# A change to a kernel

A Trainium2 kernel in raw Bass. Each change is traced through the code before it is run; then its result is given, and at the end why.

## The inputs

From the reference program:

~~~python
kernel_name = 'mk_flamingo_gated_d2_seqx_r4_4ac92a'
~~~

The reference program's inputs, by name, type and shape:

~~~text
x: float32 [8, 256, 256]
ctx_1024: float32 [8, 120, 256]
mask_Bx1xS2_bk0: bool [8, 1, 120]
mask_SxS2_fk0: float32 [256, 120]
mask_BxS2_bf0: bool [8, 120]
g_xattn: float32 [2]
g_ffn: float32 [2]
L0_xattn_Wq: float32 [256, 256]
L0_xattn_bq: float32 [256]
L0_xattn_Wk: float32 [256, 256]
L0_xattn_bk: float32 [256]
L0_xattn_Wv: float32 [256, 256]
L0_xattn_bv: float32 [256]
L0_xattn_Wo: float32 [256, 256]
L0_xattn_bo: float32 [256]
L0_ffn_Wq: float32 [16, 64, 256]
L0_ffn_Wk: float32 [16, 64, 256]
L0_ffn_Wv: float32 [8, 64, 256]
L0_ffn_Ws: float32 [16, 8, 256]
L0_ffn_Wd: float32 [16, 8, 256]
L0_ffn_Wo: float32 [8, 256, 64]
L1_xattn_W_q: float32 [256, 256]
L1_xattn_b_q: float32 [256]
L1_xattn_W_k: float32 [256, 256]
L1_xattn_b_k: float32 [256]
L1_xattn_W_v: float32 [256, 256]
L1_xattn_b_v: float32 [256]
L1_xattn_W_o: float32 [256, 256]
L1_xattn_b_o: float32 [256]
L1_ffn_Wg: float32 [256, 12]
L1_ffn_Wup: float32 [12, 256, 1024]
L1_ffn_bup: float32 [12, 1024]
L1_ffn_Wdown: float32 [12, 1024, 256]
L1_ffn_bdown: float32 [12, 256]
~~~

## The kernel

This version passes the check below. Parts that the changes do not touch are left out, as marked.

~~~python
from contextlib import ExitStack
import numpy as np
import concourse.bass as bass
from concourse import mybir
from concourse.alu_op_type import AluOpType as ALU
ACT = mybir.ActivationFunctionType
AX_X = mybir.AxisListType.X
F32 = mybir.dt.float32
F16 = mybir.dt.float16
I32 = mybir.dt.int32
U8 = mybir.dt.uint8
P = 128
SPLIT = 64.0
UNSPLIT = 1.0 / SPLIT ** 2
# ... lines 15 to 20 left out
B, SQ, D = 8, 256, 256
SK = 120
H = 16
DK = D // H
DH = 64
E0 = 8
E1, TOP1, HID = 12, 3, 1024
TILES = B * SQ // P
TPB = SQ // P
C = D // P
class Chain:
    def __init__(self, eng, sem, per=0, turn=0):
        self.eng, self.sem, self.base, self.per, self.n = eng, sem, turn * per, per, 0
# ... lines 34 to 36 left out
    def __call__(self, instruction):
        self.count(instruction)
        self.eng.wait_ge(self.sem, self.base + self.n)
    def close(self):
        assert self.n == self.per, (self.n, self.per)
def bcast(ap, n):
    return ap.unsqueeze(2).to_broadcast([ap.shape[0], ap.shape[1], n])
# ... lines 44 to 46 left out
    last = None
# ... lines 48 to 50 left out
        last = pe.matmul(out, lhs[1], rhs[0], start=False, stop=(n == len(terms) - 1))
# ... lines 52 to 56 left out
    for _ in range(NEWTON_STEPS):
# ... lines 58 to 72 left out
SETUP_BANKS = 4
STRAIGHT_AFTER = 11
def setup_stage(nc, a, s):
    with ExitStack() as ctx:
        sb = lambda name, shape, dt=F32: ctx.enter_context(nc.sbuf_tensor(name, shape, dt))
        sem = lambda name: ctx.enter_context(nc.semaphore(name))
# ... lines 79 to 84 left out
        rows = sb("bias_rows", [8, P])
# ... lines 86 to 88 left out
        ps = ctx.enter_context(nc.psum_tensor("setup_psum", [P, SETUP_BANKS + 1, 512], F32))
        x_loaded = [sem(f"x_loaded{i}") for i in range(2)]
# ... lines 91 to 95 left out
        block = ctx.enter_context(nc.Block())
# ... lines 97 to 116 left out
        def _(sp):
            x = a["x"].rearrange("b (t p) d -> p (b t) d", p=P)
            n = TILES // 2
            for i in range(2):
                sp.dma_start(s.x[:, n * i:n * i + n, :], x[:, n * i:n * i + n, :]).then_inc(x_loaded[i], 16)
            for n, k in enumerate(("Wq", "Wk", "Wv", "Wo")):
                sp.dma_start(raw0[n][:], a["L0_xattn_" + k].rearrange("(c p) o -> p c o", p=P)).then_inc(w_loaded[6], 16)
            sp.dma_start(rawwg[:], a["L1_ffn_Wg"].rearrange("(c p) o -> p c o", p=P)).then_inc(w_loaded[7], 16)
            sp.wait_ge(w_loaded[6], 64)
        @block.scalar
        def _(act):
# ... lines 128 to 136 left out
            for g, (_, dst, _) in enumerate(groups):
                act.wait_ge(transposed, g + 1)
                act.activation(flat(dst[0]), ps[:, g % SETUP_BANKS, :], ACT.Copy, scale=SPLIT).then_inc(hi_made, 1)
# ... lines 140 to 146 left out
            act.activation(s.tg[:], gates[:], ACT.Tanh).then_inc(act_step, 1)
        @block.gpsimd
        def _(pool):
            chain = Chain(pool, pool_step)
            chain(pool.memset(s.ident[:], 0.0))
            pool.affine_select(out=s.ident[:], in_=s.ident[:], compare_op=ALU.not_equal, fill=1.0, base=0,
                               pattern=[[-1, P]], channel_multiplier=1).then_inc(ident_made, 1)
# ... lines 154 to 159 left out
            for n, k in enumerate(("L0_xattn_bq", "L0_xattn_bk", "L1_xattn_b_q", "L1_xattn_b_k")):
                pool.dma_start(rows[2 * n:2 * n + 2, :], b2(k)).then_inc(small_loaded, 16)
# ... lines 162 to 172 left out
        def _(pe):
            pe.wait_ge(ident_made, 1)
            for g, (src, _, load) in enumerate(groups):
                pe.wait_ge(w_loaded[load], 16 * (4, 1, 1, 1, 2, 2)[load])
                if g >= SETUP_BANKS:
                    pe.wait_ge(bank_done, g - SETUP_BANKS + 1)
                for j in range(4):
                    last = pe.transpose(ps[:, g % SETUP_BANKS, j * P:(j + 1) * P], src[j], s.ident[:])
                last.then_inc(transposed, 1)
            pe.wait_ge(small_loaded, 16 * SMALL_LOADS)
            pe.transpose(ps[:, SETUP_BANKS, 0:8], rows[:], s.ident[0:8, 0:8])
            pe.transpose(ps[:, SETUP_BANKS, 8:8 + E1 * 8], rowsu[:], s.ident[0:E1 * 8, 0:E1 * 8]).then_inc(transposed, 1)
        @block.vector
        def _(dve):
# ... lines 187 to 189 left out
            for g, (_, dst, _) in enumerate(groups):
                if g < TILES:
                    if g % (TILES // 2) == 0:
                        dve.wait_ge(x_loaded[g // (TILES // 2)], 16)
# ... lines 194 to 212 left out
def run_slots(eng, slot, drains):
# ... lines 214 to 234 left out
def xattn_stage(nc, a, s, layer):
    t = f"x{layer}_"
    w = (s.w0, s.w1)[layer]
    with ExitStack() as ctx:
        sb = lambda name, shape, dt=F32: ctx.enter_context(nc.sbuf_tensor(t + name, shape, dt))
        sem = lambda name: ctx.enter_context(nc.semaphore(t + name))
# ... lines 241 to 243 left out
        xn = two("xn", [P, TPB, D])
        xt = two("xt", [P, 2, C, SQ], F16)
# ... lines 246 to 253 left out
        add = two("add", [P, TPB, SK])
# ... lines 255 to 257 left out
        mx = two("mx", [P, HG])
        pr = two("pr", [P, HG, SK])
        pt = two("pt", [SK, 2, HG, P], F16)
# ... lines 261 to 267 stand in the diff
        PT = lambda u: ps[0:SK, 4 + u % 2, :].rearrange("p (h q) -> p h q", h=HG)
        O = lambda ti: ps[:, 6 + ti, 0:H * (DK + 1)].rearrange("p (h d) -> p h d", h=H)
        loaded = [sem("loaded0"), sem("loaded1")]
# ... lines 271 to 288 left out
        ones_set = sem("ones_set")
        rows_zeroed = sem("rows_zeroed") if layer == 1 else None
        front_step, core_step, back_step = sem("front_step"), sem("core_step"), sem("back_step")
        block = ctx.enter_context(nc.Block())
# ... lines 293 to 298 left out
        def _(sp):
            masks = (a["mask_Bx1xS2_bk0"].rearrange("b o k -> b (o k)"), a["mask_BxS2_bf0"])[layer]
            with sp.Fori(0, B // 2) as i:
                for par in range(2):
                    b = 2 * i + par
                    sp.wait_ge(load_free, b + 1)
# ... lines 305 to 311 stand in the diff
        def _(pool):
            chain = Chain(pool, ones_set)
            for par in range(2):
# ... lines 315 to 320 stand in the diff
                    pool.wait_ge(s_max, 2 + n + 1)
                    pool.tensor_tensor(sc[u % 2][:], sc[u % 2][:], bcast(mx[u % 2][:], SK),
                                       ALU.subtract).then_inc(shifted, 1)
        @block.scalar
        def _(act):
            act.sem_inc(p_ready, 2)
            def evacuate(b, par, j):
                act.wait_ge(front_ready, XA_FRONT * b + j + 1)
                if j == XN_T:
                    ins = act.activation(xt[par][:, 0].rearrange("p c q -> p (c q)"), front, ACT.Copy, scale=SPLIT)
                elif j == CTX_T:
                    ins = act.activation(ct[par][:, 0].rearrange("p c k -> p (c k)"), front[:, 0:C * SK], ACT.Copy, scale=SPLIT)
                else:
                    dst, n, col = (qf[par], SQ, 4 * layer) if j == Q_T else (kf[par], SK, 4 * layer + 2)
                    outs = (dst, qt[par][:, 0]) if j == Q_T else (dst,)
                    for to in outs:
                        for m in range(C):
                            ins = act.activation(to[:, m, :], front[:, m * n:(m + 1) * n], ACT.Identity,
                                                 bias=s.bqk[:, col + m:col + m + 1], scale=1.0 / SPLIT)
                ins.then_inc(act_front, 1)
            def spread_keys(b, par, part):
                if part == 0:
                    act.wait_ge(front_done, XA_FRONT_CREDIT + XA_FRONT * b + K_T + 1)
                for h in range(HG * part, HG * part + HG):
                    ins = act.activation(km[par][:].rearrange("p l m h k -> p (l m) h k")[:, :, h, :],
                                         ks[par][:].rearrange("p l m k -> p (l m) k"), ACT.Copy, scale=s.head_of[:, h:h + 1])
                ins.then_inc(km_ready, 1)
# ... lines 348 to 365 left out
            def slot(b, half, par):
                for u in range(XA_UNITS):
                    earlier(b, par, u, XA_LAG - 1, pt_part)
                    if has_next(b) and u - 1 in XA_ACT:
                        evacuate(b + 1, 1 - par, u - 1)
                    if within(b, 1, B + 1):
                        if u == 0:
                            back_hi(b - 1, 0)
                        if u == 4:
                            back_hi(b - 1, 1)
                    if within(b, 0):
                        exps(b, u)
                    if has_next(b) and u in (5, 6):
                        spread_keys(b + 1, 1 - par, u - 5)
            run_slots(act, slot, 1)
        @block.tensor
        def _(pe):
# ... lines 383 to 406 left out
            def score(b, par, u):
# ... lines 408 to 411 left out
                matmul3(pe, S(u), [(pair(qt[par], m, ti * P, P),
                                    tuple(km[par][:, hl, m, h0:h0 + HG, :] for hl in range(2)))]).then_inc(s_ready, 1)
# ... lines 414 to 444 left out
            pe.wait_ge(ones_set, 4)
            score(0, 0, 0)
            score(0, 0, 1)
            def slot(b, half, par):
                for u in range(XA_UNITS):
                    earlier(b, par, u, 1, transposes)
                    if within(b, 0) and u + 2 < XA_UNITS:
                        score(b, par, u + 2)
                    elif has_next(b) and u + 2 >= XA_UNITS:
                        score(b + 1, 1 - par, u + 2 - XA_UNITS)
                    earlier(b, par, u, XA_LAG, times_v)
                    if has_next(b) and u < XA_FRONT:
                        project(b + 1, half + par, 1 - par, u)
                    if within(b, 1, B + 1):
                        if u == 0:
                            back_product(b - 1, 0)
                        if u == 3:
                            back_transposes(b - 1, 1)
                        if u == 4:
                            back_product(b - 1, 1)
                    if u == 7 and within(b, 0):
                        back_transposes(b, 0)
            run_slots(pe, slot, 1)
        @block.vector
        def _(dve):
# ... lines 470 to 477 left out
            def normalised_x(b, par):
                for ti in range(TPB):
                    tile = bass.ds(TPB * b + ti, 1)
                    ins = dve.tensor_scalar(xn[par][:, ti, :], s.x[:, tile, :], s.mv[:, tile, 0], s.rstd[:, tile],
                                            ALU.subtract, ALU.mult)
                ins.then_inc(xn_ready, 1)
# ... lines 484 to 524 left out
            def soft(b, par, u, chain):
# ... lines 526 to 530 left out
                dve.tensor_reduce(mx[u % 2][:], sc[u % 2][:], AX_X, ALU.max).then_inc(s_max, 1)
# ... lines 532 to 536 left out
            def normalise(b, par, ti, chain):
# ... lines 538 to 541 left out
                dve.tensor_tensor(cn[:, ti, :].rearrange("p (h d) -> p h d", h=H), O(ti)[:, :, 0:DK],
                                  bcast(rs[:, ti, :], DK), ALU.mult).then_inc(o_done, 1)
# ... lines 544 to 547 left out
            def update(b, ti, chain):
                j = BACK * b + 2 * ti + 1
                dve.wait_ge(back_ready, j + 1)
                dve.scalar_tensor_tensor(s.xs[:].unsqueeze(1), back[:, 0:D].unsqueeze(1), s.tgu[:, layer:layer + 1],
                                         s.x[:, bass.ds(TPB * b + ti, 1), :], ALU.mult, ALU.add).then_inc(back_done, 1)
# ... lines 553 to 561 left out
            def slot(b, half, par):
# ... lines 563 to 607 left out
GATES = 2 * H
VW = DH + 1
SPREAD = 4
GT = GROUPS // TPB
def at_head(h):
    return h % H8, h // H8
def ffn_stage(nc, a, s):
# ... lines 615 to 620 left out
    with ExitStack() as ctx:
        sb = lambda name, shape, dt=F32: ctx.enter_context(nc.sbuf_tensor(t + name, shape, dt))
        sem = lambda name: ctx.enter_context(nc.semaphore(t + name))
        two = lambda name, shape, dt=F32: [sb(f"{name}{i}", shape, dt) for i in range(2)]
        xn = two("xn", [P, TPB, D])
        xt = two("xt", [P, 2, C, SQ], F16)
# ... lines 627 to 629 left out
        work, hit = sb("work", [P, TPB * GATES, E0]), sb("hit", [P, TPB * GATES, E0])
        sel = sb("sel", [P, TPB, 2, H, E0])
        top = sb("top", [P, 2, TPB * GATES])
# ... lines 633 to 653 left out
        ps = ctx.enter_context(nc.psum_tensor(t + "ps", [P, 8, 512], F32))
        front, back = ps[:, 0, :], ps[:, 1, :]
        S = lambda h: ps[:, 2 + h % 2, :].rearrange("p (t k) -> p t k", t=TPB)
# ... lines 657 to 684 left out
        block = ctx.enter_context(nc.Block())
# ... lines 686 to 755 left out
            def slot(b, half, par):
                if within(b, 1, B + 1):
                    mask_back(b - 1, 1 - par)
                if has_next(b):
                    values_out(b + 1)
                if within(b, 1, B + 1):
                    for ti in range(TPB):
                        heads_out(b - 1, ti)
                if has_next(b):
                    values_back(b + 1)
                if within(b, 1, B + 1):
                    for ti in range(TPB):
                        heads_back(b - 1, ti)
                if has_next(b):
                    mixes_out(b + 1, 1 - par)
                    mixes_back(b + 1)
                    for ti in range(TPB):
                        head_values(b + 1, 1 - par, ti)
# ... lines 774 to 802 left out
        def _(act):
# ... lines 804 to 809 left out
            def evacuate(b, par, j):
# ... lines 811 to 823 left out
                elif what == F_Q:
                    ins = act.activation(qt[par][:, 0, 2 * r:2 * r + 2, :].rearrange("p m q -> p (m q)"), front,
                                         ACT.Copy, scale=UNSPLIT)
                elif what == F_K:
                    ins = act.activation(kt[par][:, 0, 2 * r:2 * r + 2, :].rearrange("p m q -> p (m q)"), front,
                                         ACT.Copy, scale=UNSPLIT / DH ** 0.5)
                else:
                    if r % 2 == 0 and within(b, 1):
                        act.wait_ge(v_out[r // 2], 16 * b)
                    rows = v_row[:, SPREAD * r:SPREAD * r + SPREAD].rearrange("p g x c -> p (g x) c")
                    ins = act.activation(rows[:, :, 0:DH], front.rearrange("p (g d) -> p g d", d=DH), ACT.Copy, scale=1.0 / SPLIT)
                ins.then_inc(act_front, 1)
            def exps(b, h):
# ... lines 837 to 839 left out
                for ti in range(TPB):
                    ins = act.activation(pr[h % 2][:, ti, :], S(h)[:, ti, :], ACT.Exp, bias=nb[h % 2][:, ti:ti + 1])
# ... lines 842 to 847 left out
            def back_hi(b, ti):
                act.wait_ge(back_ready, BACK * b + 2 * ti + 1)
                act.wait_ge(back_done, BACK * b + 2 * ti + 2)
                act.activation(zt[:, ti, 0].rearrange("p c q -> p (c q)"), back, ACT.Copy).then_inc(act_back, 1)
# ... lines 852 to 854 left out
            def slot(b, half, par):
                for h in range(H):
                    if h == 0 and within(b, 1):
                        evacuate(b, par, FF_FRONT - 1)
                    earlier(b, par, h, FF_LAG - 1, pt_part)
                    if has_next(b) and h >= 1:
                        evacuate(b + 1, 1 - par, h - 1)
                    if within(b, 1, B + 1):
                        for ti in range(TPB):
                            if h == HEADS_STEPS[ti]:
                                heads_hi(b - 1, ti)
                        for ti in range(TPB):
                            if h == SPLIT_STEPS[ti]:
                                back_hi(b - 1, ti)
                    if within(b, 0):
                        exps(b, h)
            run_slots(act, slot, 1)
        @block.tensor
        def _(pe):
# ... lines 874 to 876 left out
            def score(b, par, h):
# ... lines 878 to 880 left out
                rows = slice(DH * (h % 2), DH * (h % 2) + DH)
# ... lines 882 to 961 left out
            def slot(b, half, par):
                for h in range(H):
                    earlier(b, par, h, 1, transposes)
                    earlier(b, par, h, FF_LAG, times_v)
                    if has_next(b):
                        project(b + 1, 1 - par, h)
                    if within(b, 0) and h + 2 < H:
                        score(b, par, h + 2)
                    elif has_next(b) and h + 2 >= H:
                        score(b + 1, 1 - par, h + 2 - H)
                    if within(b, 1, B + 1):
                        for ti in range(TPB):
                            if h == MIX_STEPS[ti]:
                                mixed_back(b - 1, ti)
                        for ti in range(TPB):
                            if h == PRODUCT_STEPS[ti]:
                                back_product(b - 1, ti)
            run_slots(pe, slot, 1)
        @block.vector
        def _(dve):
# ... lines 982 to 985 left out
            def gate_choice(part, chain):
                chosen = sel[:].rearrange("p t v h e -> p (t v h) e")
# ... lines 988 to 1003 left out
                else:
# ... lines 1005 to 1007 left out
                    dve.scalar_tensor_tensor(mix[:], mix[:], SPLIT, sel[:, :, 0], ALU.mult, ALU.mult).then_inc(gates_ready, 1)
            def evacuate(b, par, j):
# ... lines 1010 to 1014 left out
                if what == F_XN:
                    ins = dve.scalar_tensor_tensor(xt[par][:, 1].rearrange("p c q -> p (c q)"), front, SPLIT,
                                                   xt[par][:, 0].rearrange("p c q -> p (c q)"), ALU.mult, ALU.subtract)
                elif what == F_PV:
                    ins = dve.scalar_tensor_tensor(pv_row[:, r, :, DH:2 * DH], front.rearrange("p (e d) -> p e d", e=E0), 1.0 / SPLIT,
                                                   pv_row[:, r, :, 0:DH], ALU.mult, ALU.subtract)
                elif what in (F_Q, F_K):
                    to, scale = (qt[par], UNSPLIT) if what == F_Q else (kt[par], UNSPLIT / DH ** 0.5)
                    m = slice(2 * r, 2 * r + 2)
                    ins = dve.scalar_tensor_tensor(to[:, 1, m, :].rearrange("p m q -> p (m q)"), front, scale,
                                                   to[:, 0, m, :].rearrange("p m q -> p (m q)"), ALU.mult, ALU.subtract)
                else:
                    rows = v_row[:, SPREAD * r:SPREAD * r + SPREAD].rearrange("p g x c -> p (g x) c")
                    ins = dve.scalar_tensor_tensor(rows[:, :, VW:VW + DH], front.rearrange("p (g d) -> p g d", d=DH), 1.0 / SPLIT,
                                                   rows[:, :, 0:DH], ALU.mult, ALU.subtract)
                ins.then_inc(front_done, 1)
            def normalised_x(b, par):
                for ti in range(TPB):
                    tile = bass.ds(TPB * b + ti, 1)
                    ins = dve.tensor_scalar(xn[par][:, ti, :], s.x[:, tile, :], s.mv[:, tile, 0], s.rstd[:, tile],
                                            ALU.subtract, ALU.mult)
                ins.then_inc(xn_ready, 1)
# ... lines 1037 to 1062 left out
            def maxima(b, h):
                dve.wait_ge(s_ready, H * b + h + 1)
                dve.wait_ge(p_ready, H * b + h + 1)
                dve.tensor_reduce(nb[h % 2][:], S(h), AX_X, ALU.max, negate=True).then_inc(s_max, 1)
# ... lines 1067 to 1084 left out
            def update(b, ti):
# ... lines 1086 to 1088 left out
                dve.scalar_tensor_tensor(s.xs[:].unsqueeze(1), back[:, 0:D].unsqueeze(1), s.tgu[:, 2:3],
                                         s.x[:, bass.ds(TPB * b + ti, 1), :], ALU.mult, ALU.add).then_inc(back_done, 1)
# ... lines 1091 to 1103 left out
            def slot(b, half, par):
# ... lines 1105 to 1147 left out
FF_FRONT_LINKS = 14
UPDATE_LINKS = 4
M = HID // P
BT = TPB * P
# ... lines 1152 to 1166 stand in the diff
    with eng.Fori(1, LAST_TURN) as i:
        slot(2 * i + 1, 1, i)
        slot(2 * i + 2, 0, i + 1)
    for j in range(2 * LAST_TURN + 1, NB):
# ... lines 1171 to 1184 stand in the diff
            two = lambda name, shape, dt=F32: [buf(f"{name}{i}", shape, dt) for i in range(2)]
            uraw, draw = two("uraw", [P, C, HID]), two("draw", [P, M, D])
            us, dsp = two("us", [P, 2, C, HID], F16), two("ds", [P, 2, M, D], F16)
            xg = two("xg", [P, TPB, D])
            xt = two("xt", [P, 2, C, BT], F16)
# ... lines 1190 to 1198 stand in the diff
        self.uraw, self.draw, self.us, self.dsp, self.bue = uraw, draw, us, dsp, bue
        self.u_loaded = [sem(f"u_loaded{i}") for i in range(2)]
        self.d_loaded = [sem(f"d_loaded{i}") for i in range(2)]
        self.up_hi, self.up_split = sem("up_hi"), sem("up_split")
        self.down_hi, self.down_split = sem("down_hi"), sem("down_split")
        self.u_ready, self.y_ready = sem("u_ready"), sem("y_ready")
    def load_up(self, sp, j, par, turn=0, first=False):
        e = sp.value_load(self.expert_of[0:1, bass.ds(j, 1)], min_val=0, max_val=E1 - 1)
        if not first:
            sp.wait_ge(self.up_split, j + 1)
        sp.dma_start(self.uraw[par][:],
                     self.a["L1_ffn_Wup"][bass.ds(e, 1)].rearrange("o (c p) h -> (o p) c h", p=P)).then_inc(self.u_loaded[par], 16)
    def load_down(self, sp, j, par, turn=0, first=False):
        e = sp.value_load(self.expert_of[0:1, bass.ds(j, 1)], min_val=0, max_val=E1 - 1)
        if not first:
            sp.wait_ge(self.down_split, j + 1)
        sp.dma_start(self.draw[par][:],
                     self.a["L1_ffn_Wdown"][bass.ds(e, 1)].rearrange("o (m p) d -> (o p) m d", p=P)).then_inc(self.d_loaded[par], 16)
    def split_up_hi(self, act, j, par, turn, first=False):
        act.wait_ge(self.u_loaded[par], 16 * (turn + 1))
# ... lines 1219 to 1221 left out
    def split_down_hi(self, act, j, par, turn, first=False):
        act.wait_ge(self.d_loaded[par], 16 * (turn + 1))
# ... lines 1224 to 1226 left out
    def split_up_lo(self, dve, j, par, turn=0):
        e = dve.value_load(self.expert_of[0:1, bass.ds(j, 1)], min_val=0, max_val=E1 - 1)
        dve.tensor_copy(self.bue[par][:].unsqueeze(1), self.s.bup[:, bass.ds(e, 1), :])
        dve.wait_ge(self.up_hi, j + 1)
        dve.scalar_tensor_tensor(self.us[par][:, 1], self.uraw[par][:], SPLIT, self.us[par][:, 0],
                                 ALU.mult, ALU.subtract).then_inc(self.up_split, 1)
    def split_down_lo(self, dve, j, par, turn=0):
# ... lines 1234 to 1240 stand in the diff
        sem("cw_exp"), sem("cwt_ready"), sem("cwt_done"), sem("b_ready"), sem("b_done"))
    dve_step = sem("dve_step")
    cw_ready, shifted = sem("cw_ready"), sem("shifted")
    masks_made = sem("masks_made")
    sel_ready = sem("sel_ready")
# ... lines 1246 to 1259 stand in the diff
        top = sb("top", [P, 3, TILES])
        filled, blocks, ends = sb("filled", [P, E1], I32), sb("blocks", [P, E1]), sb("ends", [P, E1])
        start = sb("start", [P, E1])
        slot_f = sb("slot_f", [P, CHOICES])
        nth, nth_f = sb("nth", [1, NB], I32), sb("nth_f", [1, NB])
        past, expert_f = sb("past", [1, NB, E1]), sb("expert_f", [1, NB])
# ... lines 1266 to 1268 left out
        RANK = ps[:, 3, 0:TILES * E1].rearrange("p (t e) -> p t e", t=TILES)
        TOTAL = ps[:, 4, 0:E1]
        block = prep.enter_context(nc.Block())
        @block.gpsimd
        def _(pool):
            chain = Chain(pool, masks_made)
# ... lines 1275 to 1283 stand in the diff
            pool.wait_ge(sent, 16 * CHOICES)
        @block.sync
        def _(sp):
            sp.wait_ge(experts_ready, 1)
            for j in range(2):
# ... lines 1289 to 1294 stand in the diff
                act.wait_ge(tr_ready, k + 1)
                if k >= 2:
                    act.wait_ge(gate_done, k - 1)
                act.activation(xt[k % 2][:, 0], tr(k).rearrange("p (c q) -> p c q", c=C),
                               ACT.Copy, scale=SPLIT).then_inc(tr_hi, 1)
            act.wait_ge(shifted, 1)
            act.activation(work[:], work[:], ACT.Exp).then_inc(cw_exp, 1)
            for q in range(TILES // 4):
                act.wait_ge(cwt_ready, q + 1)
                act.activation(cwt[:, q * 512:(q + 1) * 512], ps[0:E1, 4 + q, :], ACT.Copy).then_inc(cwt_done, 1)
            weights.split_up_hi(act, 0, 0, 0, first=True)
            weights.split_up_hi(act, 1, 1, 0, first=True)
            weights.split_down_hi(act, 0, 0, 0, first=True)
        @block.tensor
        def _(pe):
# ... lines 1310 to 1329 left out
            pe.wait_ge(sel_ready, 1)
            pe.matmul(RANK, before[:], sel16[:], start=True, stop=False)
            for tile in range(TILES - 1):
                pe.matmul(RANK[:, tile + 1:, :], ones[:], bcast_mid(sel16[:, tile, :], TILES - 1 - tile),
                          start=False, stop=(tile == TILES - 2))
            for tile in range(TILES):
                last = pe.matmul(TOTAL, ones[:], sel16[:, tile, :], start=(tile == 0), stop=(tile == TILES - 1))
            last.then_inc(counted, 1)
# ... lines 1338 to 1344 stand in the diff
                    pe.wait_ge(cwt_done, tile // 4 + 1)
                if tile >= 2:
                    pe.wait_ge(b_done, tile - 1)
                pe.matmul(ps[:, 2 + tile % 2, 0:D], cwt[:, tile * P:(tile + 1) * P], s.bdown[:],
                          start=True, stop=True).then_inc(b_ready, 1)
        def lo_part(dve, k):
            dve.wait_ge(tr_hi, k + 1)
            dve.scalar_tensor_tensor(xt[k % 2][:, 1], tr(k).rearrange("p (c q) -> p c q", c=C),
                                     SPLIT, xt[k % 2][:, 0], ALU.mult, ALU.subtract).then_inc(tr_done, 1)
        @block.vector
        def _(dve):
            chain = Chain(dve, dve_step)
            dve.sem_inc(weights.up_split, 2)
            dve.sem_inc(weights.down_split, 2)
# ... lines 1359 to 1365 stand in the diff
                    lo_part(dve, k - 1)
            lo_part(dve, B - 1)
            dve.wait_ge(gate_done, B)
            chain(dve.tensor_scalar(g[:], G, UNSPLIT, None, ALU.mult))
            src = g[:]
            for r in range(TOP1):
# ... lines 1372 to 1377 left out
                if r < TOP1 - 1:
                    chain(dve.scalar_tensor_tensor(work[:], chosen[:, r], MASKED, src, ALU.mult, ALU.add))
                    src = work[:]
            chain(dve.tensor_tensor(sel[:], chosen[:, 0], chosen[:, 1], ALU.add))
            chain(dve.tensor_tensor(sel[:], sel[:], chosen[:, 2], ALU.add))
            dve.tensor_copy(sel16[:], sel[:]).then_inc(sel_ready, 1)
# ... lines 1384 to 1389 stand in the diff
            chain(dve.tensor_copy(blocks[:], filled[:]))
            chain(dve.tensor_copy(ends[:, 0:1], blocks[:, 0:1]))
            for e in range(1, E1):
                chain(dve.tensor_tensor(ends[:, e:e + 1], ends[:, e - 1:e], blocks[:, e:e + 1], ALU.add))
            chain(dve.tensor_tensor(start[:], ends[:], blocks[:], ALU.subtract))
            chain(dve.scalar_tensor_tensor(place[:], bcast_mid(start[:], TILES), float(BT), RANK, ALU.mult, ALU.add))
            for r in range(TOP1):
                chain(dve.tensor_tensor(picked[:, r], chosen[:, r], place[:], ALU.mult))
            chain(dve.tensor_reduce(slot_f[:], picked[:].rearrange("p r t e -> p (r t) e"), AX_X, ALU.add))
            dve.tensor_copy(slot_of[:], slot_f[:]).then_inc(slots_ready, 1)
            chain(dve.tensor_tensor(past[:], bcast(nth_f[:], E1), bcast_mid(ends[0:1, :], NB), ALU.is_ge))
# ... lines 1401 to 1417 stand in the diff
            dve.wait_ge(b_done, TILES)
# ... lines 1419 to 1431 stand in the diff
    u_ready = sem("u_ready")
    h_gelu = sem("h_gelu")
    h_hi, h_done = sem("h_hi"), sem("h_done")
    y_ready = sem("y_ready")
    y_done = sem("y_done")
    block = ctx.enter_context(nc.Block())
    U = lambda q: ps[:, q, :].rearrange("p (m k) -> p m k", m=2)
    T = ps[:, UP_PAIRS, :]
    Y = lambda ti: ps[:, UP_PAIRS + 1 + ti, 0:D]
    def ahead(j, par, turn, n, do):
        if not isinstance(j, int) or j + n < NB:
            do(j + n, (par + n) % 2, turn + (par + n) // 2)
    @block.sync
# ... lines 1445 to 1469 stand in the diff
        up_part = lambda j, par, turn: weights.split_up_hi(act, j, par, turn)
        down_part = lambda j, par, turn: weights.split_down_hi(act, j, par, turn)
        def rows_part(j, par, turn):
            act.wait_ge(turned, 2 + j + 1)
            act.activation(xt[par][:, 0].rearrange("p c q -> p (c q)"), T, ACT.Copy, scale=SPLIT).then_inc(xt_hi, 1)
        def gelus(j, par, turn):
            for q in range(UP_PAIRS):
                act.wait_ge(u_ready, UP_PAIRS * (j + 2) + q + 1)
                act.wait_ge(h_done, UP_PAIRS * j + q + 1)
                for m in range(2):
                    ins = act.activation(hf[:, q, m, :], U(q)[:, m, :], ACT.Gelu, bias=weights.bue[par][:, 2 * q + m:2 * q + m + 1],
                                         scale=UNSPLIT)
                ins.then_inc(h_gelu, 1)
        rows_part(0, 0, 0)
        rows_part(1, 1, 0)
        gelus(0, 0, 0)
        def slot(j, par, turn):
            ahead(j, par, turn, 2, up_part)
            ahead(j, par, turn, 1, gelus)
            ahead(j, par, turn, 2, rows_part)
            ahead(j, par, turn, 1, down_part)
        run_blocks(act, slot)
    @block.tensor
    def _(pe):
        pe.sem_inc(u_ready, 2 * UP_PAIRS)
        pe.sem_inc(y_ready, 2 * TPB)
        pe.sem_inc(turned, 2)
        def turn_rows(j, par, turn):
            pe.wait_ge(x_loaded[par], 16 * (turn + 1))
# ... lines 1499 to 1503 left out
            last.then_inc(turned, 1)
# ... lines 1505 to 1514 left out
        def down(j, par, turn):
            pe.wait_ge(h_done, UP_PAIRS * (j + 2))
            pe.wait_ge(down_split, 2 + j + 1)
            for ti in range(TPB):
                pe.wait_ge(y_done, TPB * j + ti + 1)
                matmul3(pe, Y(ti),
                        [(tuple(hs[par][:, hl, m, ti * P:(ti + 1) * P] for hl in range(2)),
                          tuple(weights.dsp[par][:, hl, m, :] for hl in range(2))) for m in range(M)]).then_inc(y_ready, 1)
# ... lines 1523 to 1525 left out
        def slot(j, par, turn):
            ahead(j, par, turn, 1, up)
            ahead(j, par, turn, 2, turn_rows)
            down(j, par, turn)
        run_blocks(pe, slot)
    @block.vector
    def _(dve):
        dve.sem_inc(xt_split, 1)
        dve.sem_inc(h_done, UP_PAIRS)
        dve.sem_inc(y_done, TPB)
        up_part = lambda j, par, turn: weights.split_up_lo(dve, j, par)
        down_part = lambda j, par, turn: weights.split_down_lo(dve, j, par)
        def rows_part(j, par, turn):
# ... lines 1539 to 1542 left out
        def hidden(j, par, turn):
            for q in range(UP_PAIRS):
                n = UP_PAIRS * j + q
                dve.wait_ge(h_gelu, UP_PAIRS + n + 1)
                if q == 0:
                    dve.wait_ge(y_ready, TPB * (j + 1))
                dve.tensor_scalar(hs[par][:, 0, 2 * q:2 * q + 2, :], hf[:, q], SPLIT, None, ALU.mult).then_inc(h_hi, 1)
# ... lines 1550 to 1600 stand in the diff
    with ExitStack() as ctx:
        sb = lambda name, shape, dt=F32: ctx.enter_context(nc.sbuf_tensor(name, shape, dt))
        s.x = sb("x", [P, TILES, D])
        s.w0 = [sb(f"w0_{n}", [P, 2, C, D], F16) for n in "qkvo"]
# ... lines 1605 to 1607 left out
        s.fg = sb("fg", [P, 2, C, 2 * H * E0], F16)
        s.fo = sb("fo", [P, 2, E0 // 2, D], F16)
        s.wg = sb("wg", [P, 2, C, E1], F16)
        s.ident = sb("ident", [P, P])
# ... lines 1612 to 1618 stand in the diff
        s.bdown = sb("bdown", [E1, D])
        s.causal = sb("causal", [P, TPB, SK])
        s.tg, s.tgu = sb("tg", [P, 4]), sb("tgu", [P, 4])
        s.mv, s.mvs, s.bn = sb("mv", [P, TILES, 2]), sb("mvs", [P, 2]), sb("bn", [P, 6])
        s.xs = sb("xs", [P, D])
        s.var, s.nt, s.rstd = sb("var", [P, TILES]), sb("nt", [P, TILES]), sb("rstd", [P, TILES])
# ... lines 1625 to 1634 left out
def store_stage(nc, a, s, out):
    with ExitStack() as ctx:
        done = ctx.enter_context(nc.semaphore("out_stored"))
        block = ctx.enter_context(nc.Block())
        @block.sync
        def _(sp):
            sp.dma_start(out.rearrange("b (t p) d -> p (b t) d", p=P), s.x[:]).then_inc(done, 16)
            sp.wait_ge(done, 16)
# ... lines 1643 to 1664 left out
~~~

## The check

Each version is built for the chip and then run in the instruction-level simulator with its race detector on. The run must end, and the outputs must be finite and agree with the reference within bounds. A version can fail by a data race, a semaphore race, a deadlock, NaN or inf, wrong values, a read of memory that it has not written, or a refusal by the build. The simulator fills memory that was never written with NaN and refuses most reads of bytes that still belong to an earlier tile.

## Change 1, to the kernel above

~~~diff
--- before.py
+++ after.py
@@ -261,7 +261,7 @@
         rs = sb("rs", [P, TPB, H])
         cn = sb("cn", [P, TPB, D])
         cnt = sb("cnt", [P, TPB, 2, C, P], F16)
-        zeros = sb("zeros", [P, D])
+        zeros = sb("zeros", [P, WIDE])
         ps = ctx.enter_context(nc.psum_tensor(t + "ps", [P, 8, 512], F32))
         front, back = ps[:, 0, :], ps[:, 1, :]
         S = lambda u: ps[:, 2 + u % 2, 0:HG * SK].rearrange("p (h k) -> p h k", h=HG)
@@ -305,7 +305,7 @@
                     sp.dma_start(c_in[par][:], a["ctx_1024"][bass.ds(b, 1)].rearrange("o k d -> (o k) d")).then_inc(loaded[par], 16)
                     sp.dma_start(m_in[par][:], masks[bass.ds(b, 1), :].partition_broadcast(P)).then_inc(loaded[par], 16)
             if layer == 1:
-                sp.wait_ge(ones_set, 5)
+                sp.wait_ge(ones_set, 6)
                 sp.dma_start(s.rows_in.rearrange("(n p) d -> p n d", p=P), bcast_mid(zeros[:], NB * TPB)).then_inc(rows_zeroed, 16)
                 sp.wait_ge(rows_zeroed, 16)
         @block.gpsimd
@@ -315,6 +315,7 @@
                 chain(pool.memset(va[par][:, 0, :, DK:DK + 1], 1.0))
                 chain(pool.memset(va[par][:, 1, :, DK:DK + 1], 0.0))
             chain(pool.memset(zeros[:], 0.0))
+            chain(pool.memset(zeros[:, D:D + 1].bitcast(I32), TOKENS))
             with pool.Fori(0, B) as b:
                 for u in range(XA_UNITS):
                     n = XA_UNITS * b + u
@@ -1152,15 +1153,18 @@
 NB = (TOP1 * TILES * P + E1 * (BT - 1)) // BT
 CHOICES = TOP1 * TILES
 UP_PAIRS = M // 2
-GATHER_GROUP = 8
 LAST_TURN = (NB - 4) // 2
+TOKENS = TILES * P
+META = 1 + E1
+WIDE = 272
+RING = 4
 ROUTE_SEMS = ("xn_ready", "tr_ready", "tr_hi", "tr_done", "gate_done", "cw_exp", "cwt_ready",
               "cwt_done", "b_ready", "b_done", "dve_step", "cw_ready", "shifted", "masks_made",
-              "sel_ready", "counted", "slots_ready", "experts_ready", "sent")
+              "sel_ready", "counted", "slots_ready", "experts_ready", "sent", "out_based")
 EXPERT_SEMS = ("up_hi", "up_split", "down_hi", "down_split", "turned", "xt_hi", "xt_split", "u_ready",
                "h_gelu", "h_hi", "h_done", "y_ready", "y_done")
-LOAD_SEMS = tuple(f"{n}{i}" for n in ("u_loaded", "d_loaded", "x_loaded", "y_stored") for i in range(2))
-COMBINE_SEMS = ("added", "stored", *(f"fetched{n}" for n in range(CHOICES // GATHER_GROUP)))
+LOAD_SEMS = (*(f"{n}{i}" for n in ("u_loaded", "d_loaded", "x_loaded", "y_added") for i in range(2)),
+             *(f"meta_loaded{i}" for i in range(RING)))
 def run_blocks(eng, slot):
     for j in range(3):
         slot(j, j % 2, j // 2)
@@ -1171,14 +1175,13 @@
         slot(j, j % 2, j // 2)
 def moe_stage(nc, a, s, out):
     t = "m_"
-    rows_in, rows_out = s.rows_in, nc.dram_tensor("expert_out", (NB * BT, D), F32).ap()
+    rows_in = s.rows_in
     with ExitStack() as ctx:
         sb = lambda name, shape, dt=F32: ctx.enter_context(nc.sbuf_tensor(t + name, shape, dt))
         sems = {name: ctx.enter_context(nc.semaphore(t + name))
-                for name in (*ROUTE_SEMS, *EXPERT_SEMS, *LOAD_SEMS, *COMBINE_SEMS)}
+                for name in (*ROUTE_SEMS, *EXPERT_SEMS, *LOAD_SEMS)}
         sem = lambda name: sems[name]
         slot_of = sb("slot_of", [P, CHOICES], I32)
-        weight_of = sb("weight_of", [P, CHOICES])
         expert_of = sb("expert_of", [1, NB], I32)
         with ExitStack() as work:
             buf = lambda name, shape, dt=F32: work.enter_context(nc.sbuf_tensor(t + name, shape, dt))
@@ -1190,9 +1193,8 @@
             ps = work.enter_context(nc.psum_tensor(t + "ps", [P, 8, 512], F32))
             bue = two("bue", [P, M])
             weights = ExpertWeights(a, s, sem, uraw, draw, us, dsp, bue, expert_of)
-            route(nc, s, t, sem, ps, xt, rows_in, slot_of, weight_of, expert_of, weights)
-            run_experts(nc, s, t, sem, work, ps, xg, xt, rows_in, rows_out, weights)
-        combine(nc, s, t, sem, sb, rows_out, slot_of, weight_of, out)
+            route(nc, s, t, sem, ps, xt, rows_in, slot_of, expert_of, weights, out)
+            run_experts(nc, s, t, sem, work, ps, xg, xt, rows_in, out, weights)
 class ExpertWeights:
     def __init__(self, a, s, sem, uraw, draw, us, dsp, bue, expert_of):
         self.a, self.s, self.expert_of = a, s, expert_of
@@ -1234,7 +1236,7 @@
         dve.wait_ge(self.down_hi, j + 1)
         dve.scalar_tensor_tensor(self.dsp[par][:, 1], self.draw[par][:], SPLIT, self.dsp[par][:, 0],
                                  ALU.mult, ALU.subtract).then_inc(self.down_split, 1)
-def route(nc, s, t, sem, ps, xt, rows_in, slot_of, weight_of, expert_of, weights):
+def route(nc, s, t, sem, ps, xt, rows_in, slot_of, expert_of, weights, out):
     xn_ready, tr_ready, tr_hi, tr_done = sem("xn_ready"), sem("tr_ready"), sem("tr_hi"), sem("tr_done")
     gate_done = sem("gate_done")
     cw_exp, cwt_ready, cwt_done, b_ready, b_done = (
@@ -1246,14 +1248,16 @@
     counted = sem("counted")
     slots_ready = sem("slots_ready")
     experts_ready = sem("experts_ready")
-    sent = sem("sent")
+    sent, out_based = sem("sent"), sem("out_based")
     with ExitStack() as prep:
         sb = lambda name, shape, dt=F32: prep.enter_context(nc.sbuf_tensor(t + name, shape, dt))
-        xn = sb("xn", [P, TILES, D])
+        xn = sb("xn", [P, TILES, WIDE])
+        token = sb("token", [P, TILES], I32)
         g, work, hit = (sb(n, [P, TILES, E1]) for n in ("g", "work", "hit"))
         chosen = sb("chosen", [P, TOP1, TILES, E1])
         picked = sb("picked", [P, TOP1, TILES, E1])
         sel, cw = sb("sel", [P, TILES, E1]), sb("cw", [P, TILES, E1])
+        cw_out = xn[:, :, D + 1:D + META]
         sel16 = sb("sel16", [P, TILES, E1], F16)
         before, ones = sb("before", [P, P], F16), sb("ones", [P, P], F16)
         place = sb("place", [P, TILES, E1])
@@ -1275,9 +1279,12 @@
             pool.memset(ones[:], 1.0)
             chain(pool.memset(before[:], 1.0))
             pool.iota(nth[:], [[1, NB]], base=0, channel_multiplier=0)
+            pool.memset(xn[:, :, D + META:WIDE], 0.0)
+            pool.iota(token[:], [[P, TILES]], base=0, channel_multiplier=1)
             pool.affine_select(out=before[:], in_=before[:], compare_op=ALU.is_ge, fill=0.0, base=-1,
                                pattern=[[1, P]], channel_multiplier=-1).then_inc(masks_made, 1)
             pool.wait_ge(slots_ready, 1)
+            pool.wait_ge(cw_ready, 1)
             for n in range(CHOICES):
                 pool.indirect_dma_start(rows_in[:, :], bass.IndirectOffsetOnAxis(slot_of[:, n:n + 1], 0),
                                         xn[:, n % TILES, :], None).then_inc(sent, 16)
@@ -1289,6 +1296,9 @@
                 weights.load_up(sp, j, j, first=True)
             for j in range(2):
                 weights.load_down(sp, j, j, first=True)
+            sp.wait_ge(b_done, TILES)
+            sp.dma_start(out.rearrange("b (t p) d -> p (b t) d", p=P), s.x[:]).then_inc(out_based, 16)
+            sp.wait_ge(out_based, 16)
         @block.scalar
         def _(act):
             for k in range(B):
@@ -1338,7 +1348,7 @@
             pe.wait_ge(cw_ready, 1)
             for q in range(TILES // 4):
                 for ti in range(4):
-                    last = pe.transpose(ps[0:E1, 4 + q, ti * P:(ti + 1) * P], cw[:, 4 * q + ti, :], s.ident[:])
+                    last = pe.transpose(ps[0:E1, 4 + q, ti * P:(ti + 1) * P], cw_out[:, 4 * q + ti, :], s.ident[:])
                 last.then_inc(cwt_ready, 1)
             for tile in range(TILES):
                 if tile % 4 == 0:
@@ -1359,7 +1369,7 @@
             for k in range(B):
                 for ti in range(TPB):
                     tile = TPB * k + ti
-                    ins = dve.tensor_scalar(xn[:, tile, :], s.x[:, tile, :], s.mv[:, tile, 0:1],
+                    ins = dve.tensor_scalar(xn[:, tile, 0:D], s.x[:, tile, :], s.mv[:, tile, 0:1],
                                             s.rstd[:, tile:tile + 1], ALU.subtract, ALU.mult)
                 ins.then_inc(xn_ready, 1)
                 if k >= 1:
@@ -1384,6 +1394,13 @@
             dve.tensor_tensor(work[:], g[:], bcast(top[:, 0, :], E1), ALU.subtract).then_inc(shifted, 1)
             dve.wait_ge(masks_made, 2)
             dve.tensor_copy(nth_f[:], nth[:])
+            dve.tensor_copy(xn[:, :, D].bitcast(I32), token[:])
+            dve.wait_ge(cw_exp, 1)
+            chain(dve.tensor_tensor(cw[:], work[:], sel[:], ALU.mult))
+            chain(dve.tensor_reduce(top[:, 1, :], cw[:], AX_X, ALU.add))
+            chain(dve.reciprocal(top[:, 2, :], top[:, 1, :]))
+            chain(dve.tensor_scalar(top[:, 2, :], top[:, 2, :], s.tg[:, 3:4], None, ALU.mult))
+            dve.tensor_tensor(cw_out, cw[:], bcast(top[:, 2, :], E1), ALU.mult).then_inc(cw_ready, 1)
             dve.wait_ge(counted, 1)
             chain(dve.tensor_scalar(filled[:], TOTAL, float(BT - 1), None, ALU.add))
             chain(dve.tensor_scalar(filled[:], filled[:], BT.bit_length() - 1, None, ALU.logical_shift_right))
@@ -1401,17 +1418,6 @@
             chain(dve.tensor_reduce(expert_f[:], past[:], AX_X, ALU.add))
             dve.tensor_scalar(expert_of[:], expert_f[:], float(E1 - 1), None, ALU.min).then_inc(experts_ready, 1)
             dve.wait_ge(experts_ready, 1)
-            dve.wait_ge(cw_exp, 1)
-            chain(dve.tensor_tensor(cw[:], work[:], sel[:], ALU.mult))
-            chain(dve.tensor_reduce(top[:, 1, :], cw[:], AX_X, ALU.add))
-            chain(dve.reciprocal(top[:, 2, :], top[:, 1, :]))
-            chain(dve.tensor_scalar(top[:, 2, :], top[:, 2, :], s.tg[:, 3:4], None, ALU.mult))
-            dve.tensor_tensor(cw[:], cw[:], bcast(top[:, 2, :], E1), ALU.mult).then_inc(cw_ready, 1)
-            dve.wait_ge(cw_ready, 1)
-            for r in range(TOP1):
-                chain(dve.tensor_tensor(picked[:, r], chosen[:, r], cw[:], ALU.mult))
-            chain(dve.tensor_reduce(slot_f[:], picked[:].rearrange("p r t e -> p (r t) e"), AX_X, ALU.add))
-            dve.tensor_scalar(weight_of[:], slot_f[:], UNSPLIT, None, ALU.mult)
             for tile in range(TILES):
                 dve.wait_ge(b_ready, tile + 1)
                 dve.tensor_tensor(s.x[:, tile, :], s.x[:, tile, :], ps[:, 2 + tile % 2, 0:D], ALU.add).then_inc(b_done, 1)
@@ -1419,13 +1425,16 @@
             weights.split_up_lo(dve, 0, 0)
             weights.split_up_lo(dve, 1, 1)
             weights.split_down_lo(dve, 0, 0)
-def run_experts(nc, s, t, sem, ctx, ps, xg, xt, rows_in, rows_out, weights):
+def run_experts(nc, s, t, sem, ctx, ps, xg, xt, rows_in, out, weights):
     sb = lambda name, shape, dt=F32: ctx.enter_context(nc.sbuf_tensor(t + name, shape, dt))
     two = lambda name, shape, dt=F32: [sb(f"{name}{i}", shape, dt) for i in range(2)]
     hf = sb("hf", [P, UP_PAIRS, 2, BT])
     hs = two("hs", [P, 2, M, BT], F16)
     yo = two("yo", [P, TPB, D])
-    x_loaded, y_stored = ([sem(f"{n}{i}") for i in range(2)] for n in ("x_loaded", "y_stored"))
+    meta = [sb(f"meta{i}", [P, TPB, META]) for i in range(RING)]
+    x_loaded, y_added = ([sem(f"{n}{i}") for i in range(2)] for n in ("x_loaded", "y_added"))
+    meta_loaded = [sem(f"meta_loaded{i}") for i in range(RING)]
+    out_based = sem("out_based")
     up_split, down_split = weights.up_split, weights.down_split
     turned = sem("turned")
     xt_hi, xt_split = sem("xt_hi"), sem("xt_split")
@@ -1445,25 +1454,37 @@
     def _(sp):
         load_up = lambda j, par, turn: weights.load_up(sp, j, par)
         load_down = lambda j, par, turn: weights.load_down(sp, j, par)
-        def load_rows(j, par, turn):
-            sp.wait_ge(turned, j + 1)
-            sp.dma_start(xg[par][:], rows_in[bass.ds(j * BT, BT), :].rearrange("(t p) d -> p t d", p=P)).then_inc(x_loaded[par], 16)
-        def store(j, par, turn):
-            sp.wait_ge(y_done, TPB * (j + 2))
-            sp.dma_start(rows_out[bass.ds(j * BT, BT), :].rearrange("(t p) d -> p t d", p=P), yo[par][:]).then_inc(y_stored[par], 16)
+        def load_rows(j):
+            rows = rows_in[j * BT:(j + 1) * BT, :].rearrange("(t p) d -> p t d", p=P)
+            if j >= 2:
+                sp.wait_ge(turned, 2 + j - 1)
+            sp.dma_start(xg[j % 2][:], rows[:, :, 0:D]).then_inc(x_loaded[j % 2], 16)
+            if j >= RING:
+                sp.wait_ge(y_added[j % 2], 32 * ((j - RING) // 2 + 1))
+            sp.dma_start(meta[j % RING][:], rows[:, :, D:D + META]).then_inc(meta_loaded[j % RING], 16)
         for j in range(3):
-            load_rows(j, j % 2, j // 2)
+            load_rows(j)
         load_up(2, 0, 1)
-        def slot(j, par, turn):
-            if not (isinstance(j, int) and j == 0):
-                store(j - 1, 1 - par, turn)
-            ahead(j, par, turn, 3, load_up)
-            ahead(j, par, turn, 3, load_rows)
-            ahead(j, par, turn, 2, load_down)
-        run_blocks(sp, slot)
-        store(NB - 1, (NB - 1) % 2, 0)
+        for j in range(NB):
+            if j + 3 < NB:
+                load_up(j + 3, (j + 3) % 2, 0)
+                load_rows(j + 3)
+            if j + 2 < NB:
+                load_down(j + 2, j % 2, 0)
+    @block.gpsimd
+    def _(pool):
+        rows_of = out.rearrange("b s d -> (b s) d")
+        pool.wait_ge(out_based, 16)
+        for j in range(NB):
+            pool.wait_ge(y_done, TPB * (j + 2))
+            if j >= 1:
+                pool.wait_ge(y_added[1 - j % 2], 32 * ((j + 1) // 2))
+            for ti in range(TPB):
+                pool.indirect_dma_start(rows_of, bass.IndirectOffsetOnAxis(meta[j % RING][:, ti, 0:1].bitcast(I32), 0),
+                                        yo[j % 2][:, ti, :], None, bounds_check=TOKENS - 1, oob_is_err=False,
+                                        compute_op=ALU.add).then_inc(y_added[j % 2], 16)
         for par in range(2):
-            sp.wait_ge(y_stored[par], 16 * ((NB + 1 - par) // 2))
+            pool.wait_ge(y_added[par], 32 * ((NB + 1 - par) // 2))
     @block.scalar
     def _(act):
         act.sem_inc(h_gelu, UP_PAIRS)
@@ -1550,51 +1571,26 @@
                 dve.wait_ge(h_hi, n + 1)
                 dve.scalar_tensor_tensor(hs[par][:, 1, 2 * q:2 * q + 2, :], hf[:, q], SPLIT, hs[par][:, 0, 2 * q:2 * q + 2, :],
                                          ALU.mult, ALU.subtract).then_inc(h_done, 1)
-        def output(j, par, turn, wait=True):
-            if wait:
-                dve.wait_ge(y_stored[par], 16 * turn)
+        def output(j):
+            e = dve.value_load(weights.expert_of[0:1, j:j + 1], min_val=0, max_val=E1 - 1)
+            dve.wait_ge(meta_loaded[j % RING], 16 * (j // RING + 1))
+            if j >= 2:
+                dve.wait_ge(y_added[j % 2], 32 * (j // 2))
             for ti in range(TPB):
                 dve.wait_ge(y_ready, TPB * (j + 2) + ti + 1)
-                dve.tensor_copy(yo[par][:, ti, :], Y(ti)).then_inc(y_done, 1)
+                dve.tensor_scalar(yo[j % 2][:, ti, :], Y(ti), meta[j % RING][:, ti, bass.ds(e + 1, 1)], UNSPLIT,
+                                  ALU.mult, ALU.mult).then_inc(y_done, 1)
         rows_part(0, 0, 0)
         rows_part(1, 1, 0)
         hidden(0, 0, 0)
-        def slot(j, par, turn):
-            if not (isinstance(j, int) and j == 0):
-                output(j - 1, 1 - par, turn - (1 - par), not (isinstance(j, int) and j <= 2))
-            ahead(j, par, turn, 2, up_part)
-            ahead(j, par, turn, 1, hidden)
-            ahead(j, par, turn, 2, rows_part)
-            ahead(j, par, turn, 1, down_part)
-        run_blocks(dve, slot)
-        output(NB - 1, (NB - 1) % 2, (NB - 1) // 2)
-def combine(nc, s, t, sem, sb, rows_out, slot_of, weight_of, out):
-    back = sb("back", [P, CHOICES, D])
-    fetched = [sem(f"fetched{n}") for n in range(CHOICES // GATHER_GROUP)]
-    added, stored = sem("added"), sem("stored")
-    with nc.Block() as block:
-        @block.gpsimd
-        def _(pool):
-            for n in range(CHOICES):
-                pool.indirect_dma_start(back[:, n, :], None, rows_out[:, :],
-                                        bass.IndirectOffsetOnAxis(slot_of[:, n:n + 1], 0)).then_inc(fetched[n // GATHER_GROUP], 16)
-        @block.vector
-        def _(dve):
-            for n in range(CHOICES):
-                tile = n % TILES
-                if n % GATHER_GROUP == 0:
-                    dve.wait_ge(fetched[n // GATHER_GROUP], 16 * GATHER_GROUP)
-                    if n >= TILES:
-                        dve.wait_ge(added, n + GATHER_GROUP - TILES)
-                dve.scalar_tensor_tensor(s.x[:, tile, :], back[:, n, :], weight_of[:, n:n + 1], s.x[:, tile, :],
-                                         ALU.mult, ALU.add).then_inc(added, 1)
-        @block.sync
-        def _(sp):
-            for q in range(TILES // GATHER_GROUP):
-                tiles = slice(GATHER_GROUP * q, GATHER_GROUP * (q + 1))
-                sp.wait_ge(added, CHOICES - TILES + GATHER_GROUP * (q + 1))
-                sp.dma_start(out.rearrange("b (t p) d -> p (b t) d", p=P)[:, tiles, :], s.x[:, tiles, :]).then_inc(stored, 16)
-            sp.wait_ge(stored, 16 * TILES // GATHER_GROUP)
+        for j in range(NB):
+            if j >= 1:
+                output(j - 1)
+            ahead(j, j % 2, j // 2, 2, up_part)
+            ahead(j, j % 2, j // 2, 1, hidden)
+            ahead(j, j % 2, j // 2, 2, rows_part)
+            ahead(j, j % 2, j // 2, 1, down_part)
+        output(NB - 1)
 OUTPUTS = {"out": ((B, SQ, D), F32)}
 def build(nc, a, out):
     s = Store()
@@ -1612,7 +1608,7 @@
         s.head_of = sb("head_of", [P, 8])
         s.stage_step = ctx.enter_context(nc.semaphore("stage_step"))
         s.rank = sb("rank", [P, E1])
-        s.rows_in = nc.dram_tensor("expert_in", (NB * BT, D), F32).ap()
+        s.rows_in = nc.dram_tensor("expert_in", (NB * BT, WIDE), F32).ap()
         s.bqk = sb("bqk", [P, 8])
         s.bup = sb("bup", [P, E1, HID // P])
         s.bv, s.bo = sb("bv", [P, 2, D]), sb("bo", [P, 2, D])
~~~

### Trace

1. Hunks in order.
- `zeros` goes from [P, D] to [P, WIDE]. SP waits `ones_set` 6, and a second memset puts TOKENS in int32 column D.
- Constants: TOKENS = 2048, META = 13, WIDE = 272, RING = 4. The semaphore lists change.
- `moe_stage`: `rows_out`, `weight_of` and `combine` go, and `out` is passed on.
- `route`: `xn` is widened, `token` is new, and `cw_out` is a view of `xn`. The pool fills padding and token ids and waits for `cw_ready`. SP stores `s.x` to `out`. PE transposes `cw_out`. On DVE the `cw` computation moves ahead of `dve.wait_ge(counted, 1)`.
- `run_experts`: a `meta` ring, straight-line SP and DVE loops, and pool scatter-adds into `out` through `y_added`.
- `rows_in` becomes (NB * BT, WIDE).

2. `zeros`. The pool chain counts 2 per `par`, so 4; the two memsets of `zeros` make 5 and 6. SP waits 6, so both have landed before the broadcast store. The second memset overlaps the first, but `chain` waits after each. PE's `ones_set` 4 still covers the `va` columns. Every row of `rows_in` starts with 272 written columns, and padding rows carry token 2048. This closes at `sp.wait_ge(ones_set, 6)`.

3. Metadata columns of `xn`. Columns 0:256 come from `tensor_scalar`, 256 from the `token` copy, 257:269 from `cw_out`, 269:272 from the pool memset, which totals 272. Is `token` ready for DVE? The pool issues the iota before the affine_select that brings `masks_made` to 2, and DVE waits 2. Core k works through its own share in order, and the affine_select completes only when all eight cores have signalled. Ids up to 2047 are exact in fp32 conversion. The pool waits for `slots_ready` and `cw_ready` before the scatters, so all 272 columns are written by then.

4. The moved weights. DVE increments `shifted`, waits `masks_made`, copies the ids, then waits `cw_exp`. ACT reaches `act.wait_ge(shifted, 1)` after its transposes loop and runs Exp without needing anything later from DVE. No cycle. `cw`, `top[:, 1]` and `top[:, 2]` are chained; the last write is `cw_out` with `.then_inc(cw_ready, 1)`.

5. What did the old place of `cw_ready` order? In the old code DVE computed `filled` from TOTAL, `place` from RANK, the slots and `expert_of` first, and only then incremented `cw_ready`. PE began `pe.wait_ge(cw_ready, 1)` work after those PSUM reads. Now the increment comes before `dve.wait_ge(counted, 1)`, so it says nothing of the later reads.
- TOTAL is `ps[:, 4, 0:E1]`: bank 4, columns 0 to 11, all 128 partitions.
- RANK is `ps[:, 3, 0:TILES * E1]`: bank 3, columns 0 to 191.

6. PE after the count: `last.then_inc(counted, 1)`, then `pe.wait_ge(cw_ready, 1)`, then the transposes. For q = 0, ti = 0 the output is `ps[0:E1, 4, 0:128]`: bank 4, partitions 0 to 11, columns 0 to 127. This covers TOTAL's bytes on those 12 partitions.
DVE's read is `chain(dve.tensor_scalar(filled[:], TOTAL, ...))`, behind only `counted`. Can PE be held until that read? The transpose needs `counted` (its own earlier work) and `cw_ready` (already given by DVE before the read). No other wait stands between `last.then_inc(counted, 1)` and the transpose. If PE finishes counting after DVE's weights, both engines start together at `counted`; if DVE is late, `cw_ready` releases PE while DVE still has to pass `counted` and issue the read. In both cases the read and the write are unordered, on one bank and quadrant. The Trainium skill's PSUM page says a TensorE write and a VectorE read there collide without arbitration. This is a race on every schedule as far as the ordering goes.

7. RANK meets the same. The bias matmuls write `ps[:, 2 + tile % 2, 0:D]`; tile 1 goes to bank 3, columns 0:256, over RANK. Its waits are `cwt_done` (ACT after the transposes) and, only for tile ≥ 2, `b_done`. DVE reads RANK at `place`, after the chain of `ends` adds, e = 1 to 11. Nothing ties tile 1's matmul to that read, and the DVE chain of more than a dozen links makes an early overwrite likely. The slots would then be corrupt as well.

8. Experts, NB = 9204 // 256 = 35. `load_rows(2)` waits `turned` 3, after block 0; `load_rows(4)` waits `turned` 5 and `y_added[0]` 32, meaning both scatters of block 0; `load_rows(34)` waits `y_added[0]` 32 * 16 = 512, block 30. SP at step j waits on block j − 1's add, whose weights and rows were requested by step j − 2 or before. No cycle. DVE's `output(2)` waits `y_added[0]` 32 before refilling `yo[0]`. `meta_loaded[r]` has one load in flight.

9. Scatter-adds. Pool at j = 1 waits `y_added[0]` 32, at j = 2 `y_added[1]` 32, at j = 34 `y_added[1]` 544, so blocks are serial. The skill's DMA page warns that accumulates to the same bytes lose additions without a wait. Inside one block, the two DMAs hold rows of one expert, and a token chooses an expert once, so the rows differ; padding id 2048 exceeds `TOKENS - 1` and is excluded by the bounds check. End waits: 32 * 18 = 576 and 32 * 17 = 544. The base store is ordered by `b_done` 16 and `out_based`.

10. Operand checks. `meta[...][:, ti, bass.ds(e + 1, 1)]` is a [P, 1] fp32 scalar with e + 1 ≤ 12 < 13. Y is the only PSUM input. The number of `value_load` registers in the unrolled loops depends on the builder and is not decided by the printed lines.

11. Ranking. The earliest fault is in `route`: the early `cw_ready` frees PE to overwrite TOTAL in bank 4 and then RANK in bank 3 while DVE's reads are pending, with no wait between them. Wrong slots would follow, but the unordered access comes first. The forecast is a data race in PSUM.

Verdict before the run: it fails with a data race (chance of passing: 4 in 100).

### Result

The version failed with a data race.

~~~text
PsumBankConflict: PSUM bank conflict (core 0): PE WRITE(m_ps) and the earlier DVE READ(m_ps) both use PSUM bank 4, partitions 0-31, and nothing orders them: the earlier instruction is DVE instruction #1907 and engine PE is only synchronized with DVE instructions through #1906.
Prior Instruction I-16402 : DVE TensorScalarPtr wait:S[m_counted]>=1 out=[dt.int32@m_filled_set:[[12, 128], [1, 12]]] in=[dt.float32@m_ps_set+2048:[[4096, 128], [1, 12]], 255] op0=AluOpType.add reverse0=False op1=AluOpType.bypass reverse1=False apply_transpose=False is_tensor_scalar_addr=False is_scalar_tensor_tensor=False is_tensor_tensor_scan=False negate_second_output=False  update:S[m_dve_step]++1
Current Instruction I-16259 :  PE Matmult wait:S[m_cw_ready]>=1 out=[dt.float32@m_ps_set+2048:[[4096, 12], [1, 128]]] in=[dt.float32@ident_set:[[128, 128], [1, 128]], dt.float32@m_xn_set+257:[[4352, 128], [1, 12]]] start_tensor_calc=True stop_tensor_calc=True is_transpose=True tile_size=(128, 32) tile_position=(0, 0) 
~~~

## Trying a fix

Steps 5 and 6 found it: DVE instruction #1907 is the `filled` read of TOTAL, while PE, released by `m_cw_ready`, knows DVE only through #1906 and transposes into bank 4. Step 7 names RANK likewise. PE must also wait for `slots_ready`, which follows both reads.

~~~diff
--- before.py
+++ after.py
@@ -1347,4 +1347,5 @@
             last.then_inc(counted, 1)
             pe.wait_ge(cw_ready, 1)
+            pe.wait_ge(slots_ready, 1)
             for q in range(TILES // 4):
                 for ti in range(4):
~~~

`slots_ready` rises after the chained reads of TOTAL and RANK, so the transposes into bank 4 and the bias matmuls into bank 3 are both ordered. DVE reaches it needing only `counted`, which PE gives earlier, so no cycle appears. The count of 1 serves Pool and PE alike. The main remaining risk is a fault in the scatter-adds or the metadata ring that the first stop hid. Chance of passing: 77 in 100.

The patched version passed the check.

The run passed, so with `pe.wait_ge(slots_ready, 1)` the version completes without a race; it was not run on a chip. The patch cures the fault: both PSUM reads come before `slots_ready`. It gives up overlap of the transposes and bias matmuls with DVE's slot computation, and the moved weights stay in place. The scatter-adds and the metadata ring, named as the remaining risk, passed in the same run. The check reported no other fault.

## Why change 1 failed

The deciding rule is in the message and in the Trainium skill's PSUM page: a TensorE write and a VectorE read in one bank and quadrant must be ordered. In the kernel before the change, DVE incremented `cw_ready` only after the chained reads of TOTAL and RANK, so that one wait protected both banks. That page says overlap raises `PSUM_COLLISION` and that colliding reads mostly return wrong data, so a run on a chip could give wrong values; it was not run there.

The trace in hindsight. Step 6 decided it, with the pair, bank and missing order that the message prints; step 5 supplied what the old place of `cw_ready` had ordered. Step 7's second fault, tile 1's matmul over RANK in bank 3, is not in the message and no run showed it alone; by the code it existed, and the patched version lacks it, since `slots_ready` follows the read of RANK. The corrupted slots in step 7 stay a likely consequence. The counts recompute: NB = 9204 // 256 = 35, and the last waits are 512, 544 and 576. Step 10 left the registers of `value_load` to the builder; the patched version passed with the same loops, which settles it for the build and simulator.

To carry over. When a producer's increment is moved earlier in its queue, list every read and write that used to precede it, and check whether an engine released by it touches the same bytes or, in PSUM, the same bank and quadrant.
